# A change to a kernel

A Trainium2 kernel in Tile for eight cores. Each change is traced through the code before it is run; then its result is given, and at the end why.

## The inputs

From the reference program:

~~~python
kernel_name = 'mk_seq_postln_d1_jaxref_r4_69a562'
_drawn_inputs = setup_float32
def setup_float32(seed: int=0):
    np.random.seed(seed)
    _w = jnp.asarray
    def _L0_attn_setup():
        import jax, jax.numpy as jnp
        import numpy as np
        B, L, D = (2, 512, 256)
        H, HD = (16, 64)
        LD = 64
        key = jax.random.key(0)
        ks = jax.random.split(key, 6)
        s = lambda fan_in: 1.0 / np.sqrt(fan_in)
        x_bld = jax.random.normal(ks[0], (B, L, D), dtype=jnp.float32)
        Wq = jax.random.normal(ks[1], (D, H, HD), dtype=jnp.float32) * s(D)
        Wkv_down = jax.random.normal(ks[2], (D, LD), dtype=jnp.float32) * s(D)
        Wk_up = jax.random.normal(ks[3], (LD, H, HD), dtype=jnp.float32) * s(LD)
        Wv_up = jax.random.normal(ks[4], (LD, H, HD), dtype=jnp.float32) * s(LD)
        Wout = jax.random.normal(ks[5], (H, HD, D), dtype=jnp.float32) * s(H * HD)
        return {'x_bld': x_bld, 'Wq': Wq, 'Wkv_down': Wkv_down, 'Wk_up': Wk_up, 'Wv_up': Wv_up, 'Wout': Wout}
    _L0_attn_in = _L0_attn_setup()
    def _L0_ffn_setup():
        import math
        import jax, jax.numpy as jnp
        import numpy as np
        CAPACITY_FACTOR = 1.25
        key = jax.random.key(0)
        ks = jax.random.split(key, 5)
        B, S, H, F, E = (4, 1024, 256, 256, 32)
        scale_in = 1.0 / math.sqrt(H)
        scale_mid = 1.0 / math.sqrt(F)
        return {'x': jax.random.normal(ks[0], (B, S, H), dtype=jnp.float32), 'w_router': jax.random.normal(ks[1], (H, E), dtype=jnp.float32) * scale_in, 'w_gate': jax.random.normal(ks[2], (E, H, F), dtype=jnp.float32) * scale_in, 'w_up': jax.random.normal(ks[3], (E, H, F), dtype=jnp.float32) * scale_in, 'w_down': jax.random.normal(ks[4], (E, F, H), dtype=jnp.float32) * scale_mid}
    _L0_ffn_in = _L0_ffn_setup()
    _d = {'L0_attn_x_bld': _L0_attn_in['x_bld'], 'L0_attn_Wq': _L0_attn_in['Wq'], 'L0_attn_Wkv_down': _L0_attn_in['Wkv_down'], 'L0_attn_Wk_up': _L0_attn_in['Wk_up'], 'L0_attn_Wv_up': _L0_attn_in['Wv_up'], 'L0_attn_Wout': _L0_attn_in['Wout'], 'L0_ffn_w_router': _L0_ffn_in['w_router'], 'L0_ffn_w_gate': _L0_ffn_in['w_gate'], 'L0_ffn_w_up': _L0_ffn_in['w_up'], 'L0_ffn_w_down': _L0_ffn_in['w_down']}
    _x0 = _d['L0_attn_x_bld']
    _d['L0_attn_x_bld'] = jax.random.normal(jax.random.fold_in(jax.random.key(0), 1), (8, 1024, 256), dtype=_x0.dtype)
    del _x0
    return _d
def setup_float32(seed=0):
    import zlib
    import numpy as np
    out = dict(_drawn_inputs(seed))
    spreads = {}
    factors = {}
    for name, (base, spread) in spreads.items():
        noise = np.random.default_rng([zlib.crc32(name.encode()), seed]).standard_normal(out[name].shape)
        drawn = base * np.exp(spread * noise) if base else spread * noise
        out[name] = jnp.asarray(drawn.astype(out[name].dtype))
    for name, factor in factors.items():
        out[name] = (out[name] * factor).astype(out[name].dtype)
    return out
def setup_inputs():
    return {k: jnp.asarray(v).astype(jnp.bfloat16) for k, v in setup_float32(0).items()}
~~~

## The kernel

This version passes the check below.

~~~python
from collections import deque
import numpy as np
import concourse.bass as bass
import concourse.tile as tile
from concourse.libnrt import get_dma_mask_from_physical, logical_to_physical_core_id
from concourse.replica_groups import CoreAddress
from concourse import mybir
BF = mybir.dt.bfloat16
F16 = mybir.dt.float16
F32 = mybir.dt.float32
I32 = mybir.dt.int32
U32 = mybir.dt.uint32
ACT = mybir.ActivationFunctionType
ALU = mybir.AluOpType
AX = mybir.AxisListType
L, D, H, LD, E, F = 1024, 256, 16, 64, 32, 256
NP = H // 2
CAP = 320
S = 32
NJ = E * S // 128
EPS = 1e-5
GROUPS = [(0, 3), (3, 3), (6, 2)]
ALLC = [list(range(8))]
def input_shard_spec():
    return {"L0_attn_x_bld": (("core_a", "core_b", "hbm"), None, None)}
def kernel(tc, ins, outs):
    nc = tc.nc
    x = ins["L0_attn_x_bld"]
    Wq, Wkvd, Wku, Wvu, Wo = (ins["L0_attn_" + n] for n in ("Wq", "Wkv_down", "Wk_up", "Wv_up", "Wout"))
    Wr, Wg, Wu, Wd = (ins["L0_ffn_w_" + n] for n in ("router", "gate", "up", "down"))
    out = outs[0]
    with (
        tc.sbuf_pool(name="const", bufs=1) as cp,
        tc.sbuf_pool(name="work", bufs=2) as wp,
        tc.sbuf_pool(name="pp", bufs=10) as pp,
        tc.tile_pool(name="dram", bufs=1, space=bass.MemoryType.DRAM) as dp,
        tc.tile_pool(name="ps_s", bufs=5, space=bass.MemoryType.PSUM) as ps_s,
        tc.tile_pool(name="ps_y", bufs=1, space=bass.MemoryType.PSUM) as ps_y,
        tc.tile_pool(name="ps_m", bufs=2, space=bass.MemoryType.PSUM) as ps_m,
    ):
        xv = x[0].rearrange("(t p) d -> p t d", p=128)
        xt = [cp.tile([128, n, D], BF, name=f"xt{g}") for g, (_, n) in enumerate(GROUPS)]
        wqv = Wq.rearrange("(k p) h e -> p k (h e)", p=128)
        wqa = cp.tile([128, 2, 128], BF, name="wqa")
        wqb = cp.tile([128, 2, 384], BF, name="wqb")
        wqc = cp.tile([128, 2, 512], BF, name="wqc")
        wku = cp.tile([64, H * LD], BF, name="wku")
        wkv1 = cp.tile([128, 2, 64], BF, name="wkv1")
        wvu = cp.tile([64, H * LD], BF, name="wvu")
        wo = cp.tile([128, NP, D], BF, name="wo", tag="r")
        wr = cp.tile([128, 2, E], BF, name="wr")
        nc.sync.dma_start(xt[0][:], xv[:, 0:3, :])
        nc.scalar.dma_start(wqa[:], wqv[:, :, 0:128])
        nc.scalar.dma_start(wku[:], Wku.rearrange("c h e -> c (h e)"))
        nc.sync.dma_start(wkv1[:], Wkvd.rearrange("(k p) c -> p k c", p=128))
        nc.sync.dma_start(xt[1][:], xv[:, 3:6, :])
        nc.scalar.dma_start(wqb[:], wqv[:, :, 128:512])
        nc.sync.dma_start(xt[2][:], xv[:, 6:8, :])
        nc.sync.dma_start(wqc[:], wqv[:, :, 512:1024])
        nc.sync.dma_start(wvu[:], Wvu.rearrange("c h e -> c (h e)"))
        nc.sync.dma_start(wo[:], Wo.rearrange("(a b) e o -> (b e) a o", b=2))
        nc.sync.dma_start(wr[:], Wr.rearrange("(k p) e -> p k e", p=128))
        def wqs(p, k):
            if p == 0:
                return wqa[:, k, :]
            if p < 4:
                return wqb[:, k, (p - 1) * 128 : p * 128]
            return wqc[:, k, (p - 4) * 128 : (p - 3) * 128]
        ident = cp.tile([128, 128], BF, name="ident")
        nc.gpsimd.memset(ident[:], 0.0)
        nc.gpsimd.affine_select(ident[:], ident[:], [[-1, 128]], ALU.not_equal, 1.0, base=0, channel_multiplier=1)
        bd = cp.tile([128, NP, 128], BF, name="bd", tag="bd")
        nc.gpsimd.memset(bd[:], 0.0)
        wvT = cp.tile([128, NP, 128], BF, name="wvT")
        nc.gpsimd.memset(wvT[:], 0.0)
        tri = cp.tile([128, 128], BF, name="tri")
        nc.gpsimd.memset(tri[:], 1.0)
        nc.gpsimd.affine_select(tri[:], tri[:], [[1, 128]], ALU.is_gt, 0.0, base=0, channel_multiplier=-1)
        ones = cp.tile([128, 128], BF, name="ones")
        nc.gpsimd.memset(ones[:], 1.0)
        iot = cp.tile([128, E * S], F16, name="iot")
        nc.gpsimd.iota(iot[:], [[1, E * S]], base=0, channel_multiplier=0, allow_small_or_imprecise_dtypes=True)
        iof = cp.tile([128, E], F32, name="iof")
        nc.gpsimd.iota(iof[:], [[1, E]], base=0, channel_multiplier=0, allow_small_or_imprecise_dtypes=True)
        one0 = cp.tile([16, 128], F32, name="one0")
        nc.gpsimd.memset(one0[:], 0.0)
        nc.gpsimd.memset(one0[0:1, :], 1.0)
        zt = cp.tile([128, 1, D], BF, name="zt")
        nc.gpsimd.memset(zt[:], 0.0)
        wgu = cp.tile([128, E, 2, 2 * F], BF, name="wgu")
        wd = cp.tile([128, E, 2, D], BF, name="wd")
        xs = [dp.tile([E * S, D], BF, name=f"xs{g}") for g in range(2)]
        ys = [dp.tile([E * S, D], BF, name=f"ys{g}") for g in range(2)]
        for c in range(0, E, 4):
            nc.sync.dma_start(wgu[:, c : c + 4, :, 0:F], Wg[c : c + 4].rearrange("e (k p) f -> p e k f", p=128))
            nc.sync.dma_start(wgu[:, c : c + 4, :, F : 2 * F], Wu[c : c + 4].rearrange("e (k p) f -> p e k f", p=128))
            nc.sync.dma_start(wd[:, c : c + 4], Wd[c : c + 4].rearrange("e (k p) f -> p e k f", p=128))
            if c in (4, 8):
                nc.sync.dma_start(xs[c // 4 - 1][:].rearrange("(a p) d -> p a d", p=128), zt[:].broadcast_to([128, NJ, D]))
        pid = nc.sync.partition_id()
        below = nc.inline_tensor(np.tril(np.ones((8, 8), np.float32), -1), name="below_tab")
        rmask = cp.tile([16, 8], F32, name="rmask")
        nc.sync.dma_start(rmask[:], below[bass.ds(pid, 1), :].broadcast_to([16, 8]))
        load = {"a": 0.0, "v": 0.0}
        def vcopy(o, i):
            nc.vector.tensor_copy(o, i)
        def acopy(o, i):
            nc.scalar.activation(o, i, ACT.Copy)
        def evac(o, i):
            cols = int(np.prod(i.shape[1:]))
            a, v = cols / 1.2 + 51, cols / 0.96 + 65
            if load["a"] + a < load["v"] + v:
                load["a"] += a
                acopy(o, i)
            else:
                load["v"] += v
                vcopy(o, i)
        wkvd = cp.tile([128, 2, 128], BF, name="wkvd")
        xT = [cp.tile([128, 2, n * 128], BF, name=f"xT{g}") for g, (_, n) in enumerate(GROUPS)]
        latT = [cp.tile([128, n * 128], BF, name=f"latT{g}") for g, (_, n) in enumerate(GROUPS)]
        lat = [cp.tile([128, n, LD + 1], BF, name=f"lat{g}") for g, (_, n) in enumerate(GROUPS)]
        tile_of = {}
        for g, (t0, n) in enumerate(GROUPS):
            for t in range(n):
                tile_of[t0 + t] = (g, t)
        def prep_x(g, cpy):
            n = GROUPS[g][1]
            pt = ps_m.tile([128, 2, n * 128], BF, name="pxt", tag="m")
            for t in range(n):
                for k in range(2):
                    nc.tensor.transpose(pt[:, k, t * 128 : t * 128 + 128], xt[g][:, t, k * 128 : k * 128 + 128], ident[:])
            cpy(xT[g][:], pt[:])
        def prep_lat(g, cpy):
            n = GROUPS[g][1]
            pl = ps_m.tile([128, n * 128], F32, name="pl", tag="m")
            for k in range(2):
                nc.tensor.matmul(pl[:], wkvd[:, k, :], xT[g][:, k, :], start=k == 0, stop=k == 1)
            cpy(latT[g][:], pl[:])
            nc.vector.memset(lat[g][:, :, LD : LD + 1], 1.0)
            pn = ps_m.tile([128, n, LD], F32, name="pn", tag="m")
            for t in range(n):
                for k in range(2):
                    nc.tensor.matmul(pn[:, t, :], xT[g][:, k, t * 128 : t * 128 + 128], wkvd[:, k, 0:LD], start=k == 0, stop=k == 1)
            vcopy(lat[g][:, :, 0:LD], pn[:])
        wqT = cp.tile([128, NP, 256], BF, name="wqT", tag="wqT")
        wqf = [cp.tile([128, 2, 128], BF, name=f"wqf{p}") for p in range(NP)]
        def blockdiag(dst, src):
            pv = ps_m.tile([128, NP, 64], BF, name="pv", tag="m")
            for p in range(NP):
                nc.tensor.transpose(pv[:, p, :], src[:, p * 128 : p * 128 + 128], ident[0:64, 0:64])
            vcopy(dst[0:64, :, 0:64], pv[0:64])
            vcopy(dst[64:128, :, 64:128], pv[64:128])
        def fold_t(p0, p1, cpy):
            pq = ps_m.tile([128, p1 - p0, 256], BF, name="pq", tag="m")
            for p in range(p0, p1):
                for k in range(2):
                    nc.tensor.transpose(pq[:, p - p0, k * 128 : k * 128 + 128], wqs(p, k), ident[:])
            cpy(wqT[:, p0:p1, :], pq[:])
        def fold_q(p, cpy):
            pw = ps_m.tile([128, 2, 128], F32, name="pw", tag="m")
            for k in range(2):
                nc.tensor.matmul(pw[:, k, :], wqT[:, p, k * 128 : k * 128 + 128], bd[:, p, :], start=True, stop=True)
            cpy(wqf[p][:], pw[:])
        w2 = cp.tile([128, NP, D], BF, name="w2")
        def fold_out(p):
            pw = ps_m.tile([128, 2, D], F32, name="pw2", tag="m")
            for j in range(2):
                nc.tensor.matmul(pw[:, j, :], wvT[:, p + j, :], wo[:, p + j, :], start=True, stop=True)
            vcopy(w2[:, p : p + 2, :], pw[:])
        qTs = {}
        def proj(g, p):
            W = GROUPS[g][1] * 128
            pq = ps_m.tile([128, W], F32, name="pqp", tag="m")
            for k in range(2):
                nc.tensor.matmul(pq[:], wqf[p][:, k, :], xT[g][:, k, :], start=k == 0, stop=k == 1)
            qT = wp.tile([128, W], BF, name="qT", tag="qT", bufs=4)
            evac(qT[:], pq[:])
            qTs[g, p] = qT
        yns = [cp.tile([128, n, H * LD], BF, name=f"yn{g}", tag=f"yn{g % 2}") for g, (_, n) in enumerate(GROUPS)]
        rcs = cp.tile([128, len(GROUPS), NP, 6], F32, name="rcs")
        pys = {}
        def score(batch):
            tiles = []
            for segs in batch:
                ss = [ps_s.tile([128, 512], F32, name="s", tag="s") for _ in range(2)]
                for g, p, kt, q0, nq, o in segs:
                    kg, kk = tile_of[kt]
                    for h in range(2):
                        nc.tensor.matmul(
                            ss[h][:, o * 128 : (o + nq) * 128],
                            latT[kg][64 * h : 64 * h + 64, kk * 128 : kk * 128 + 128],
                            qTs[g, p][64 * h : 64 * h + 64, q0 * 128 : (q0 + nq) * 128],
                            start=True,
                            stop=True,
                        )
                tiles.append(ss)
            res = []
            for segs, ss in zip(batch, tiles):
                w = (segs[-1][5] + segs[-1][4]) * 128
                pts = []
                for h in range(2):
                    pt = pp.tile([128, 512], BF, name="pt", tag="p")
                    load["a"] += w / 1.2 + 51
                    nc.scalar.activation(pt[:, 0:w], ss[h][:, 0:w], ACT.Exp, scale=0.125)
                    dg = [o for g, p, kt, q0, nq, o in segs if kt == GROUPS[g][0] + q0]
                    while dg:
                        m = 1
                        while m < len(dg) and dg[m] == dg[0] + m:
                            m += 1
                        v = pt[:, dg[0] * 128 : (dg[0] + m) * 128].rearrange("p (m q) -> p m q", m=m)
                        nc.gpsimd.affine_select(v, v, [[0, m], [1, 128]], ALU.is_ge, 0.0, base=0, channel_multiplier=-1)
                        dg = dg[m:]
                    pts.append(pt)
                res.append((segs, pts))
            return res
        def pv_parts(batch):
            parts = []
            for segs, pts in batch:
                for sg in segs:
                    if not parts or parts[-1][0] != sg[:2]:
                        parts.append((sg[:2], []))
                    parts[-1][1].append((sg, pts))
            return parts
        def pv(part):
            (g, p), items = part
            t0, n = GROUPS[g]
            first = (g, p) not in pys
            if first:
                pys[g, p] = ps_y.tile([128, n, 2, LD + 1], F32, name="py", tag="y")
            py = pys[g, p]
            for (_, _, kt, q0, nq, o), pts in items:
                kg, kk = tile_of[kt]
                for h in range(2):
                    for qt in range(q0, q0 + nq):
                        nc.tensor.matmul(
                            py[:, qt, h, :],
                            pts[h][:, (o + qt - q0) * 128 : (o + qt - q0 + 1) * 128],
                            lat[kg][:, kk, :],
                            start=first,
                            stop=kt == max(0, t0 + qt - 1),
                            skip_group_check=True,
                        )
                        first = False
            sg = items[-1][0]
            if (g, p, sg[2], sg[3] + sg[4] - 1) in lastb:
                rc = rcs[:, g, p, 0 : 2 * n].rearrange("p (q h o) -> p q h o", h=2, o=1)
                with tc.high_priority():
                    nc.vector.reciprocal(rc, py[:, :, :, LD : LD + 1])
                    nc.vector.tensor_tensor(
                        yns[g][:, :, p * 128 : p * 128 + 128].rearrange("p q (h c) -> p q h c", h=2),
                        py[:, :, :, 0:LD],
                        rc.broadcast_to([128, n, 2, LD]),
                        ALU.mult,
                    )
                load["v"] += 102 + n * 128 / 0.96 + 70
                return p == NP - 1
            return False
        def rsqrt(var, n, tag):
            ve = wp.tile([128, n], F32, name="ve", tag=tag + "ve")
            nc.vector.tensor_scalar(ve[:], var, EPS, None, ALU.add)
            ti = wp.tile([128, n], I32, name="ti", tag=tag + "ti")
            nc.vector.tensor_scalar(ti[:], ve[:].bitcast(I32), 1, None, ALU.arith_shift_right)
            y = wp.tile([128, n], F32, name="y", tag=tag + "y")
            nc.vector.tensor_scalar(y[:].bitcast(I32), ti[:], -1.0, float(0x5F3759DF), ALU.mult, ALU.add)
            for _ in range(2):
                a = wp.tile([128, n], F32, name="a", tag=tag + "a")
                nc.vector.tensor_tensor(a[:], y[:], y[:], ALU.mult)
                nc.vector.scalar_tensor_tensor(a[:], a[:], -0.5, ve[:], ALU.mult, ALU.mult)
                y2 = wp.tile([128, n], F32, name="y2", tag=tag + "y")
                nc.vector.scalar_tensor_tensor(y2[:], a[:], 1.5, y[:], ALU.add, ALU.mult)
                y = y2
            return y
        def layernorm(r, n, o, tag):
            st = wp.tile([128, n, 6], F32, name="st", tag=tag + "st")
            mv = wp.tile([128, n, 2], F32, name="mv", tag=tag + "mv")
            for t in range(n):
                nc.vector.bn_stats(st[:, t, :], r[:, t, :])
                nc.vector.bn_aggr(mv[:, t, :], st[:, t, :])
            rs = rsqrt(mv[:, :, 1], n, tag)
            for t in range(n):
                nc.vector.tensor_scalar(o[:, t, :], r[:, t, :], mv[:, t, 0:1], rs[:, t : t + 1], ALU.subtract, ALU.mult)
        st_ = {}
        state = {"hold": 0, "tail": False}
        def post(g, tail):
            t0, n = GROUPS[g]
            c1 = acopy if tail else evac
            r = cp.tile([128, n, D], F32, name=f"r{g}", tag="r")
            for t in range(n):
                pyt = ps_m.tile([128, NP, 128], BF, name="pyt", tag="m")
                for p in range(NP):
                    nc.tensor.transpose(pyt[:, p, :], yns[g][:, t, p * 128 : p * 128 + 128], ident[:])
                yT = wp.tile([128, NP, 128], BF, name="yT", tag="yT")
                c1(yT[:], pyt[:])
                yield 520
                po = ps_m.tile([128, D], F32, name="po", tag="m")
                for p in range(NP):
                    nc.tensor.matmul(po[:], yT[:, p, :], w2[:, p, :], start=p == 0, stop=p == NP - 1)
                nc.vector.tensor_tensor(r[:, t, :], po[:], xt[g][:, t, :], ALU.add)
                yield 1050
            x1 = cp.tile([128, n, D], BF, name=f"x1{g}")
            layernorm(r, n, x1, "l1")
            yield -4
            x1T = cp.tile([128, 2, n * 128], BF, name=f"x1T{g}", tag="x1T")
            px = ps_m.tile([128, 2, n * 128], BF, name="px", tag="m")
            for t in range(n):
                for k in range(2):
                    nc.tensor.transpose(px[:, k, t * 128 : t * 128 + 128], x1[:, t, k * 128 : k * 128 + 128], ident[:])
            c1(x1T[:], px[:])
            yield 390
            pl = ps_m.tile([128, n, E], F32, name="plg", tag="m")
            for t in range(n):
                for k in range(2):
                    nc.tensor.matmul(pl[:, t, :], x1T[:, k, t * 128 : t * 128 + 128], wr[:, k, :], start=k == 0, stop=k == 1)
            lg = wp.tile([128, n, E], F32, name="lg", tag="lg")
            vcopy(lg[:], pl[:])
            mx = wp.tile([128, n, 8], F32, name="mx", tag="mx")
            ix = wp.tile([128, n, 8], U32, name="ix", tag="ix")
            for t in range(n):
                nc.vector.max(mx[:, t, :], lg[:, t, :])
                nc.vector.max_index(ix[:, t, :], mx[:, t, :], lg[:, t, :])
            ixf = wp.tile([128, n, 1], F32, name="ixf", tag="ixf")
            vcopy(ixf[:], ix[:, :, 0:1])
            oh = cp.tile([128, n, E], BF, name=f"oh{g}")
            nc.vector.tensor_tensor(
                oh[:], iof[:].unsqueeze(1).broadcast_to([128, n, E]), ixf[:].broadcast_to([128, n, E]), ALU.is_equal
            )
            yield -3
            pr = ps_m.tile([128, n + 1, E], F32, name="pr", tag="m")
            for t in range(n):
                for u in range(t):
                    nc.tensor.matmul(pr[:, t, :], ones[:], oh[:, u, :], start=u == 0, stop=False)
                nc.tensor.matmul(pr[:, t, :], tri[:], oh[:, t, :], start=t == 0, stop=True)
            for t in range(n):
                nc.tensor.matmul(pr[:, n, :], ones[:], oh[:, t, :], start=t == 0, stop=t == n - 1)
            cnt = cp.tile([128, E], F32, name=f"cnt{g}")
            vcopy(cnt[:], pr[:, n, :])
            tmp = wp.tile([128, n, E], F32, name="tmp", tag="tmp")
            nc.vector.tensor_tensor(tmp[:], pr[:, 0:n, :], oh[:], ALU.mult)
            rk = cp.tile([128, n, 1], F32, name=f"rk{g}")
            nc.vector.tensor_reduce(rk[:], tmp[:], AX.X, ALU.add)
            big = wp.tile([128, n, 1], F32, name="big", tag="big")
            nc.vector.tensor_scalar(big[:], rk[:], float(S), 1.0e6, ALU.is_ge, ALU.mult)
            nc.vector.tensor_tensor(big[:], big[:], rk[:], ALU.add)
            slf = cp.tile([128, n, 1], F32, name=f"slf{g}")
            nc.vector.scalar_tensor_tensor(slf[:], ixf[:], float(S), big[:], ALU.mult, ALU.add)
            lm = wp.tile([128, n, E], F32, name="lm", tag="lm")
            nc.vector.tensor_tensor(lm[:], lg[:], mx[:, :, 0:1].broadcast_to([128, n, E]), ALU.subtract)
            le = wp.tile([128, n, E], F32, name="le", tag="le")
            nc.scalar.activation(le[:], lm[:], ACT.Exp)
            st_[g] = dict(x1=x1, oh=oh, cnt=cnt, rk=rk, slf=slf, le=le)
        def gate(g):
            n = GROUPS[g][1]
            gs = wp.tile([128, n, 1], F32, name="gs", tag="gs")
            nc.vector.tensor_reduce(gs[:], st_[g]["le"][:], AX.X, ALU.add)
            gt = cp.tile([128, n, 1], F32, name=f"gt{g}")
            nc.vector.reciprocal(gt[:], gs[:])
            st_[g]["gt"] = gt
        def ffn(xsT, yl, silu=False):
            def up(j):
                if state["tail"]:
                    pg = ps_s.tile([128, 512], F32, name="pg", tag="s")
                else:
                    pg = ps_m.tile([128, 512], F32, name="pg", tag="m")
                for k in range(2):
                    for i in range(4):
                        nc.tensor.matmul(
                            pg[32 * i : 32 * i + 32, :],
                            xsT[:, k, j * 128 + i * S : j * 128 + (i + 1) * S],
                            wgu[:, 4 * j + i, k, :],
                            start=k == 0,
                            stop=k == 1,
                            skip_group_check=True,
                            tile_position=(0, 32 * i),
                        )
                load["a"] += 270
                load["v"] += 670
                th = wp.tile([128, F], BF, name="th", tag="th")
                h = wp.tile([128, F], BF, name="h", tag="h", bufs=4)
                if silu:
                    nc.scalar.activation(th[:], pg[:, 0:F], ACT.Silu)
                    nc.vector.tensor_tensor(h[:], th[:], pg[:, F : 2 * F], ALU.mult)
                else:
                    nc.scalar.activation(th[:], pg[:, 0:F], ACT.Tanh, scale=0.5)
                    sg = wp.tile([128, F], BF, name="sg", tag="sg")
                    nc.vector.scalar_tensor_tensor(sg[:], th[:], 1.0, pg[:, 0:F], ALU.add, ALU.mult)
                    nc.vector.scalar_tensor_tensor(h[:], sg[:], 0.5, pg[:, F : 2 * F], ALU.mult, ALU.mult)
                return h
            def tr(j, h):
                ph = ps_m.tile([128, 2, 128], BF, name="ph", tag="m")
                for f in range(2):
                    nc.tensor.transpose(ph[:, f, :], h[:, f * 128 : f * 128 + 128], ident[:])
                hT = wp.tile([128, 2, 128], BF, name="hT", tag="hT", bufs=3)
                (acopy if state["tail"] else evac)(hT[:], ph[:])
                return hT
            def down(j, hT):
                pd = ps_m.tile([128, D], F32, name="pd", tag="m")
                for f in range(2):
                    for i in range(4):
                        nc.tensor.matmul(
                            pd[32 * i : 32 * i + 32, :],
                            hT[:, f, i * S : i * S + S],
                            wd[:, 4 * j + i, f, :],
                            start=f == 0,
                            stop=f == 1,
                            skip_group_check=True,
                            tile_position=(0, 32 * i),
                        )
                (evac if not state["tail"] else acopy if j % 2 else vcopy)(yl[:, j, :], pd[:])
            hs, hTs = {}, {}
            for j in range(NJ + 4):
                if j < NJ:
                    hs[j] = up(j)
                if 0 <= j - 4 < NJ:
                    down(j - 4, hTs.pop(j - 4))
                yield 900
                if 0 <= j - 2 < NJ:
                    hTs[j - 2] = tr(j - 2, hs.pop(j - 2))
                    yield 150
        def moe_dma(g):
            n = GROUPS[g][1]
            x1, slf = st_[g]["x1"], st_[g]["slf"]
            sl = cp.tile([128, n], U32, name=f"sl{g}")
            vcopy(sl[:], slf[:, :, 0])
            gate(g)
            yield -1
            prev = []
            for t in range(n):
                sc = nc.gpsimd.indirect_dma_start(
                    out=xs[g][:],
                    out_offset=bass.IndirectOffsetOnAxis(ap=sl[:, t : t + 1], axis=0),
                    in_=x1[:, t, :],
                    in_offset=None,
                    bounds_check=E * S - 1,
                    oob_is_err=False,
                )
                for a in prev:
                    tc.declare_no_dep(sc.ins, a.ins, reason="distinct rows")
                prev.append(sc)
                yield -1
            xsl = cp.tile([128, NJ, D], BF, name=f"xsl{g}", tag="xsl")
            ld = nc.sync.dma_start(xsl[:], xs[g][:].rearrange("(a p) d -> p a d", p=128))
            for a in prev:
                tc.add_manual_dep(
                    ld.ins, a.ins.name, mybir.DependencyInfo(mybir.DependencyClass.Sync, mybir.DependencyReason.DATA), reason="scattered rows"
                )
            yield -6
            xsT = cp.tile([128, 2, E * S], BF, name=f"xsT{g}", tag="xsT")
            for a in range(0, NJ, 4):
                pz = ps_m.tile([128, 2, 512], BF, name="pz", tag="m")
                for i in range(4):
                    for k in range(2):
                        nc.tensor.transpose(pz[:, k, i * 128 : i * 128 + 128], xsl[:, a + i, k * 128 : k * 128 + 128], ident[:])
                evac(xsT[:, :, a * 128 : a * 128 + 512], pz[:])
                yield 520
            yl = cp.tile([128, NJ, D], BF, name=f"yl{g}", tag="yl")
            yield from ffn(xsT, yl)
            nc.sync.dma_start(ys[g][:].rearrange("(a p) d -> p a d", p=128), yl[:])
            og = cp.tile([128, n, D], BF, name=f"og{g}")
            nc.vector.memset(og[:], 0.0)
            yield -6
            for t in range(n):
                nc.gpsimd.indirect_dma_start(
                    out=og[:, t, :],
                    out_offset=None,
                    in_=ys[g][:],
                    in_offset=bass.IndirectOffsetOnAxis(ap=sl[:, t : t + 1], axis=0),
                    bounds_check=E * S - 1,
                    oob_is_err=False,
                )
            st_[g]["og"] = [og[:, t, :] for t in range(n)]
        def moe_pe(g):
            n = GROUPS[g][1]
            x1, slf = st_[g]["x1"], st_[g]["slf"]
            P = cp.tile([128, n, E * S], BF, name="P", tag="wqT")
            for t in range(n):
                nc.vector.tensor_scalar(P[:, t, :], iot[:], slf[:, t, :], None, ALU.is_equal)
            xsT = cp.tile([128, 2, E * S], BF, name="xsTp", tag="xsT")
            for c in range(2):
                for k in range(2):
                    px = ps_s.tile([128, 512], F32, name="pxs", tag="s")
                    for t in range(n):
                        nc.tensor.matmul(
                            px[:], x1[:, t, k * 128 : k * 128 + 128], P[:, t, c * 512 : c * 512 + 512], start=t == 0, stop=t == n - 1
                        )
                    (vcopy, acopy)[k](xsT[:, k, c * 512 : c * 512 + 512], px[:])
            PT = cp.tile([128, NJ, n * 128], BF, name="PT", tag="bd")
            for c in range(0, NJ, 4):
                pz = ps_m.tile([128, 4, n * 128], BF, name="pzt", tag="m")
                for j in range(4):
                    for t in range(n):
                        nc.tensor.transpose(pz[:, j, t * 128 : t * 128 + 128], P[:, t, (c + j) * 128 : (c + j + 1) * 128], ident[:])
                (vcopy, acopy)[c // 4](PT[:, c : c + 4, :], pz[:])
            yl = cp.tile([128, NJ, D], BF, name="ylp", tag="yl")
            for _ in ffn(xsT, yl, True):
                pass
            gate(g)
            po = ps_m.tile([128, n, D], F32, name="pog", tag="m")
            for t in range(n):
                for j in range(NJ):
                    nc.tensor.matmul(
                        po[:, t, :], PT[:, j, t * 128 : t * 128 + 128], yl[:, j, :], start=j == 0, stop=j == NJ - 1, skip_group_check=True
                    )
            st_[g]["og"] = [po[:, t, :] for t in range(n)]
        prep_x(0, vcopy)
        vcopy(wkvd[:, :, 0:64], wkv1[:])
        vcopy(wkvd[:, :, 64:128], wkv1[:])
        blockdiag(bd, wku)
        fold_t(0, 1, acopy)
        prep_lat(0, acopy)
        fold_q(0, vcopy)
        fold_t(1, 4, acopy)
        proj(0, 0)
        fold_q(1, vcopy)
        def setup():
            prep_x(1, evac)
            yield 400
            prep_lat(1, evac)
            yield 600
            prep_x(2, evac)
            yield 300
            prep_lat(2, evac)
            yield 400
            blockdiag(wvT, wvu)
            yield 300
            for p in range(0, NP, 2):
                fold_out(p)
                yield 280
        blocks, lastb = [], set()
        for g, (t0, n) in enumerate(GROUPS):
            for p in range(NP):
                blocks += [(g, p, t0 + q, q) for q in range(n)]
                blocks += [(g, p, kt, q) for kt in range(t0 + n) for q in range(max(0, kt - t0 + 1), n)]
                lastb.add(blocks[-1])
        t0s = [t0 for t0, _ in GROUPS]
        steps = []
        for i in range(0, len(blocks), 4):
            segs = []
            for o, (g, p, kt, q) in enumerate(blocks[i : i + 4]):
                if segs and segs[-1][:3] == (g, p, kt) and segs[-1][3] + segs[-1][4] == q and kt != t0s[g] + segs[-1][3]:
                    segs[-1] = segs[-1][:4] + (segs[-1][4] + 1, segs[-1][5])
                else:
                    segs.append((g, p, kt, q, 1, o))
            steps.append(segs)
        order = [(g, p) for g in range(len(GROUPS)) for p in range(NP)]
        need = {}
        for i, segs in enumerate(steps):
            for sg in segs:
                need.setdefault(sg[:2], i // 2)
        bg = deque([setup()])
        def run_bg():
            if state["hold"] > 0:
                state["hold"] -= 1
                return
            while bg:
                try:
                    c = next(bg[0])
                except StopIteration:
                    bg.popleft()
                    continue
                if c < 0:
                    state["hold"] = -c
                return
        done = []
        nproj, nfold = 2, 2
        proj(0, 1)
        ordered = tc.manual_schedule(engines={mybir.EngineType.PE, mybir.EngineType.Activation})
        ordered.__enter__()
        for b in range(len(steps) // 2 + 1):
            batch = steps[2 * b : 2 * b + 2]
            lo = max(0, 2 * b - 3)
            hi = max(0, 2 * b - 1) if batch else len(steps)
            parts = deque(pv_parts(done[lo:hi]))
            jobs = []
            while nfold < NP and need[order[nfold]] <= b + 2:
                jobs.append((fold_q, (nfold, evac)))
                nfold += 1
            if b == 0:
                jobs.append((fold_t, (4, 8, evac)))
            while nproj < len(order) and need[order[nproj]] <= b + 1:
                jobs.append((proj, order[nproj]))
                nproj += 1
            nfill = max(0, 3 - len(jobs))
            def do_part():
                part = parts.popleft()
                if pv(part) and part[0][0] < 2:
                    (bg.appendleft if part[0][0] else bg.append)(post(part[0][0], False))
                    bg.append(moe_dma(part[0][0]))
            def do_job():
                nonlocal nfill
                if jobs:
                    f, a = jobs.pop(0)
                    f(*a)
                elif nfill:
                    nfill -= 1
                    run_bg()
            if len(parts) > 1:
                do_part()
            if batch:
                done += score(batch)
            do_job()
            while parts:
                do_part()
                do_job()
            while jobs or nfill:
                do_job()
        ordered.__exit__(None, None, None)
        state["tail"] = True
        while 1 not in st_:
            for _ in bg.popleft():
                pass
        for _ in post(2, True):
            pass
        fos = []
        def accept(g, thr):
            n = GROUPS[g][1]
            d = st_[g]
            tmp = wp.tile([128, n, E], F32, name="tmp2", tag="tmp")
            nc.vector.tensor_tensor(tmp[:], d["oh"][:], thr[:].unsqueeze(1).broadcast_to([128, n, E]), ALU.mult)
            th = wp.tile([128, n, 1], F32, name="tht", tag="tht")
            nc.vector.tensor_reduce(th[:], tmp[:], AX.X, ALU.add)
            ac = cp.tile([128, n, 1], F32, name=f"ac{g}")
            nc.vector.tensor_tensor(ac[:], d["rk"][:], th[:], ALU.is_lt)
            nc.vector.tensor_tensor(ac[:], ac[:], d["gt"][:], ALU.mult)
            nc.vector.tensor_tensor(d["x1"][:], d["x1"][:], d["x1"][:], ALU.add)
            d["ac"] = ac
        def finalize(g):
            t0, n = GROUPS[g]
            d = st_[g]
            r2 = cp.tile([128, n, D], F32, name="r2", tag="r")
            for t in range(n):
                nc.vector.scalar_tensor_tensor(r2[:, t, :], d["og"][t], d["ac"][:, t, :], d["x1"][:, t, :], ALU.mult, ALU.add)
            fo = cp.tile([128, n, D], BF, name=f"fo{g}", tag=("xsl", "yn1", "yn0")[g])
            layernorm(r2, n, fo, "l2")
            nc.sync.dma_start(out[0].rearrange("(t p) d -> p t d", p=128)[:, t0 : t0 + n, :], fo[:])
            fos.append(fo)
        def send(cc):
            for arm in tc.SwitchCoreId([mybir.EngineType.Pool, mybir.EngineType.SP], n=128):
                me = arm.logical % 8
                phys = [logical_to_physical_core_id(arm.logical - me + r, arm.node_id_4) for r in range(8)]
                masks = [get_dma_mask_from_physical(phys[r], phys[0]) for r in range(8)]
                dst = CoreAddress.from_physical(phys[0])
                if me == 0:
                    cc.wait_entry_barrier(synchronizes=[])
                for g, (t0, n) in enumerate(GROUPS):
                    if me == 0:
                        cc.wait_inc(cc.sems[g], sum(m.bit_count() for m in masks[1:]), acquire=[allos[g][:]])
                        for r in range(1, 8):
                            nc.sync.dma_start(
                                out[r].rearrange("(t p) d -> p t d", p=128)[:, t0 : t0 + n, :],
                                allos[g][r].rearrange("p (t d) -> p t d", t=n),
                            )
                    else:
                        cc.remote_dma(
                            allos[g][me],
                            fos[g][:].rearrange("p t d -> p (t d)"),
                            remote_sem=cc.sems[g],
                            pid=dst.pnc,
                            routing_id=dst.rid,
                            dma_engine_mask=masks[me],
                        )
        mine = cp.tile([16, E], F32, name="mine")
        nc.vector.tensor_tensor(mine[:], st_[0]["cnt"][0:16, :], st_[1]["cnt"][0:16, :], ALU.add)
        nc.vector.tensor_tensor(mine[:], mine[:], st_[2]["cnt"][0:16, :], ALU.add)
        every = cp.tile([16, 8, E], F32, name="every")
        allos = [dp.tile([8, 128, n * D], BF, name=f"allo{g}") for g, (_, n) in enumerate(GROUPS)]
        with tc.collective(replica_groups=ALLC, shared_outs=[every[:]] + [a[:] for a in allos], sems=4) as cc:
            inc = cc.remote_dma_broadcast_einops(every[:], mine[:], remote_sem=cc.sems[3], repeat="R p f -> S p R f")
            cc.wait_inc(cc.sems[3], inc, acquire=[every[:]])
            for b in bg:
                for _ in b:
                    pass
            ev = wp.tile([16, 8, E], F32, name="ev", tag="ev")
            nc.vector.tensor_tensor(ev[:], every[:], rmask[:].unsqueeze(2).broadcast_to([16, 8, E]), ALU.mult)
            off = wp.tile([16, E], F32, name="off", tag="off")
            nc.vector.tensor_reduce(off[:], ev[:].rearrange("p r e -> p e r"), AX.X, ALU.add)
            po = ps_m.tile([128, E], F32, name="pof", tag="m")
            nc.tensor.matmul(po[:], one0[:], off[:], start=True, stop=True)
            thr = [cp.tile([128, E], F32, name=f"thr{g}") for g in range(3)]
            nc.vector.tensor_scalar(thr[0][:], po[:], -1.0, float(CAP), ALU.mult, ALU.add)
            for g in range(2):
                nc.vector.tensor_tensor(thr[g + 1][:], thr[g][:], st_[g]["cnt"][:], ALU.subtract)
                accept(g, thr[g])
                finalize(g)
            moe_pe(2)
            accept(2, thr[2])
            finalize(2)
            send(cc)
~~~

## The check

Each version is built for the chip and then run in the instruction-level simulator with its race detector on. The run must end, and the outputs must be finite and agree with the reference within bounds. A version can fail by a data race, a semaphore race, a deadlock, NaN or inf, wrong values, a read of memory that it has not written, or a refusal by the build. The simulator fills memory that was never written with NaN and refuses most reads of bytes that still belong to an earlier tile. Tile gives a tile its slot at its first write; tiles of one tag take their slots in the order in which the code first writes them, while other ready work may be reordered; a deadlock over slots is found when the kernel is built.

## Change 1, to the kernel above

~~~diff
--- before.py
+++ after.py
@@ -176,7 +176,8 @@
             qT = wp.tile([128, W], BF, name="qT", tag="qT", bufs=4)
             evac(qT[:], pq[:])
             qTs[g, p] = qT
-        yns = [cp.tile([128, n, H * LD], BF, name=f"yn{g}", tag=f"yn{g % 2}") for g, (_, n) in enumerate(GROUPS)]
+        yTs = [cp.tile([128, NP, n * 128], BF, name=f"yT{g}", tag=f"yn{g % 2}") for g, (_, n) in enumerate(GROUPS)]
+        yns = {}
         rcs = cp.tile([128, len(GROUPS), NP, 6], F32, name="rcs")
         pys = {}
         def score(batch):
@@ -221,6 +222,14 @@
                         parts.append((sg[:2], []))
                     parts[-1][1].append((sg, pts))
             return parts
+        newy = []
+        def ytr(g, p):
+            n = GROUPS[g][1]
+            yn = yns.pop((g, p))
+            pyt = ps_m.tile([128, n * 128], BF, name="pyt", tag="m")
+            for t in range(n):
+                nc.tensor.transpose(pyt[:, t * 128 : t * 128 + 128], yn[:, t, :], ident[:])
+            evac(yTs[g][:, p, :], pyt[:])
         def pv(part):
             (g, p), items = part
             t0, n = GROUPS[g]
@@ -244,10 +253,13 @@
             sg = items[-1][0]
             if (g, p, sg[2], sg[3] + sg[4] - 1) in lastb:
                 rc = rcs[:, g, p, 0 : 2 * n].rearrange("p (q h o) -> p q h o", h=2, o=1)
+                yn = wp.tile([128, n, 128], BF, name="yn", tag="yn", bufs=3)
+                yns[g, p] = yn
+                newy.append((g, p))
                 with tc.high_priority():
                     nc.vector.reciprocal(rc, py[:, :, :, LD : LD + 1])
                     nc.vector.tensor_tensor(
-                        yns[g][:, :, p * 128 : p * 128 + 128].rearrange("p q (h c) -> p q h c", h=2),
+                        yn[:].rearrange("p q (h c) -> p q h c", h=2),
                         py[:, :, :, 0:LD],
                         rc.broadcast_to([128, n, 2, LD]),
                         ALU.mult,
@@ -255,50 +267,46 @@
                 load["v"] += 102 + n * 128 / 0.96 + 70
                 return p == NP - 1
             return False
-        def rsqrt(var, n, tag):
+        def layernorm(r, n, o, tag, mv=None):
+            if mv is None:
+                st = wp.tile([128, n, 6], F32, name="st", tag=tag + "st")
+                mv = wp.tile([128, n, 2], F32, name="mv", tag=tag + "mv")
+                for t in range(n):
+                    nc.vector.bn_stats(st[:, t, :], r[:, t, :])
+                    nc.vector.bn_aggr(mv[:, t, :], st[:, t, :])
             ve = wp.tile([128, n], F32, name="ve", tag=tag + "ve")
-            nc.vector.tensor_scalar(ve[:], var, EPS, None, ALU.add)
+            nc.vector.tensor_scalar(ve[:], mv[:, :, 1], EPS, 256.0, ALU.add, ALU.mult)
             ti = wp.tile([128, n], I32, name="ti", tag=tag + "ti")
             nc.vector.tensor_scalar(ti[:], ve[:].bitcast(I32), 1, None, ALU.arith_shift_right)
             y = wp.tile([128, n], F32, name="y", tag=tag + "y")
             nc.vector.tensor_scalar(y[:].bitcast(I32), ti[:], -1.0, float(0x5F3759DF), ALU.mult, ALU.add)
-            for _ in range(2):
+            for c in (-3.0, -12.0):
                 a = wp.tile([128, n], F32, name="a", tag=tag + "a")
-                nc.vector.tensor_tensor(a[:], y[:], y[:], ALU.mult)
-                nc.vector.scalar_tensor_tensor(a[:], a[:], -0.5, ve[:], ALU.mult, ALU.mult)
+                for t in range(n):
+                    nc.vector.scalar_tensor_tensor(a[:, t : t + 1], y[:, t : t + 1], ve[:, t : t + 1], y[:, t : t + 1], ALU.mult, ALU.mult)
                 y2 = wp.tile([128, n], F32, name="y2", tag=tag + "y")
-                nc.vector.scalar_tensor_tensor(y2[:], a[:], 1.5, y[:], ALU.add, ALU.mult)
+                nc.vector.scalar_tensor_tensor(y2[:], a[:], c, y[:], ALU.add, ALU.mult)
                 y = y2
-            return y
-        def layernorm(r, n, o, tag):
-            st = wp.tile([128, n, 6], F32, name="st", tag=tag + "st")
-            mv = wp.tile([128, n, 2], F32, name="mv", tag=tag + "mv")
-            for t in range(n):
-                nc.vector.bn_stats(st[:, t, :], r[:, t, :])
-                nc.vector.bn_aggr(mv[:, t, :], st[:, t, :])
-            rs = rsqrt(mv[:, :, 1], n, tag)
-            for t in range(n):
-                nc.vector.tensor_scalar(o[:, t, :], r[:, t, :], mv[:, t, 0:1], rs[:, t : t + 1], ALU.subtract, ALU.mult)
+            for t in range(n):
+                nc.vector.tensor_scalar(o[:, t, :], r[:, t, :], mv[:, t, 0:1], y[:, t : t + 1], ALU.subtract, ALU.mult)
         st_ = {}
-        state = {"hold": 0, "tail": False}
+        state = {"turn": 0, "tail": False}
         def post(g, tail):
             t0, n = GROUPS[g]
             c1 = acopy if tail else evac
             r = cp.tile([128, n, D], F32, name=f"r{g}", tag="r")
-            for t in range(n):
-                pyt = ps_m.tile([128, NP, 128], BF, name="pyt", tag="m")
-                for p in range(NP):
-                    nc.tensor.transpose(pyt[:, p, :], yns[g][:, t, p * 128 : p * 128 + 128], ident[:])
-                yT = wp.tile([128, NP, 128], BF, name="yT", tag="yT")
-                c1(yT[:], pyt[:])
-                yield 520
+            st = wp.tile([128, n, 6], F32, name="st", tag="l1st")
+            mv = wp.tile([128, n, 2], F32, name="mv", tag="l1mv")
+            for t in range(n):
                 po = ps_m.tile([128, D], F32, name="po", tag="m")
                 for p in range(NP):
-                    nc.tensor.matmul(po[:], yT[:, p, :], w2[:, p, :], start=p == 0, stop=p == NP - 1)
+                    nc.tensor.matmul(po[:], yTs[g][:, p, t * 128 : t * 128 + 128], w2[:, p, :], start=p == 0, stop=p == NP - 1)
                 nc.vector.tensor_tensor(r[:, t, :], po[:], xt[g][:, t, :], ALU.add)
+                nc.vector.bn_stats(st[:, t, :], r[:, t, :])
+                nc.vector.bn_aggr(mv[:, t, :], st[:, t, :])
                 yield 1050
             x1 = cp.tile([128, n, D], BF, name=f"x1{g}")
-            layernorm(r, n, x1, "l1")
+            layernorm(r, n, x1, "l1", mv)
             yield -4
             x1T = cp.tile([128, 2, n * 128], BF, name=f"x1T{g}", tag="x1T")
             px = ps_m.tile([128, 2, n * 128], BF, name="px", tag="m")
@@ -376,7 +384,7 @@
                 load["v"] += 670
                 th = wp.tile([128, F], BF, name="th", tag="th")
                 h = wp.tile([128, F], BF, name="h", tag="h", bufs=4)
-                if silu:
+                if silu or (silu is None and state["tail"]):
                     nc.scalar.activation(th[:], pg[:, 0:F], ACT.Silu)
                     nc.vector.tensor_tensor(h[:], th[:], pg[:, F : 2 * F], ALU.mult)
                 else:
@@ -418,6 +426,8 @@
                     yield 150
         def moe_dma(g):
             n = GROUPS[g][1]
+            while g not in st_:
+                yield 0
             x1, slf = st_[g]["x1"], st_[g]["slf"]
             sl = cp.tile([128, n], U32, name=f"sl{g}")
             vcopy(sl[:], slf[:, :, 0])
@@ -453,7 +463,7 @@
                 evac(xsT[:, :, a * 128 : a * 128 + 512], pz[:])
                 yield 520
             yl = cp.tile([128, NJ, D], BF, name=f"yl{g}", tag="yl")
-            yield from ffn(xsT, yl)
+            yield from ffn(xsT, yl, None)
             nc.sync.dma_start(ys[g][:].rearrange("(a p) d -> p a d", p=128), yl[:])
             og = cp.tile([128, n, D], BF, name=f"og{g}")
             nc.vector.memset(og[:], 0.0)
@@ -547,19 +557,26 @@
             for sg in segs:
                 need.setdefault(sg[:2], i // 2)
         bg = deque([setup()])
+        holds = {}
         def run_bg():
-            if state["hold"] > 0:
-                state["hold"] -= 1
-                return
-            while bg:
-                try:
-                    c = next(bg[0])
-                except StopIteration:
-                    bg.popleft()
-                    continue
-                if c < 0:
-                    state["hold"] = -c
-                return
+            for i in (0, 1):
+                k = (state["turn"] + i) % 2
+                while k < len(bg):
+                    gen = bg[k]
+                    if holds.get(id(gen), 0) > 0:
+                        holds[id(gen)] -= 1
+                        break
+                    try:
+                        c = next(gen)
+                    except StopIteration:
+                        del bg[k]
+                        continue
+                    if c == 0:
+                        break
+                    if c < 0:
+                        holds[id(gen)] = -c
+                    state["turn"] = 1 - k
+                    return
         done = []
         nproj, nfold = 2, 2
         proj(0, 1)
@@ -576,6 +593,8 @@
                 nfold += 1
             if b == 0:
                 jobs.append((fold_t, (4, 8, evac)))
+            while newy:
+                jobs.append((ytr, newy.pop(0)))
             while nproj < len(order) and need[order[nproj]] <= b + 1:
                 jobs.append((proj, order[nproj]))
                 nproj += 1
@@ -583,6 +602,8 @@
             def do_part():
                 part = parts.popleft()
                 if pv(part) and part[0][0] < 2:
+                    while newy:
+                        ytr(*newy.pop(0))
                     (bg.appendleft if part[0][0] else bg.append)(post(part[0][0], False))
                     bg.append(moe_dma(part[0][0]))
             def do_job():
@@ -608,6 +629,8 @@
         while 1 not in st_:
             for _ in bg.popleft():
                 pass
+        while newy:
+            ytr(*newy.pop(0))
         for _ in post(2, True):
             pass
         fos = []
@@ -633,15 +656,16 @@
             layernorm(r2, n, fo, "l2")
             nc.sync.dma_start(out[0].rearrange("(t p) d -> p t d", p=128)[:, t0 : t0 + n, :], fo[:])
             fos.append(fo)
-        def send(cc):
+        def send(cc, gs):
             for arm in tc.SwitchCoreId([mybir.EngineType.Pool, mybir.EngineType.SP], n=128):
                 me = arm.logical % 8
                 phys = [logical_to_physical_core_id(arm.logical - me + r, arm.node_id_4) for r in range(8)]
                 masks = [get_dma_mask_from_physical(phys[r], phys[0]) for r in range(8)]
                 dst = CoreAddress.from_physical(phys[0])
-                if me == 0:
+                if me == 0 and gs[0] == 0:
                     cc.wait_entry_barrier(synchronizes=[])
-                for g, (t0, n) in enumerate(GROUPS):
+                for g in gs:
+                    t0, n = GROUPS[g]
                     if me == 0:
                         cc.wait_inc(cc.sems[g], sum(m.bit_count() for m in masks[1:]), acquire=[allos[g][:]])
                         for r in range(1, 8):
@@ -684,4 +708,4 @@
             moe_pe(2)
             accept(2, thr[2])
             finalize(2)
-            send(cc)
+            send(cc, [0, 1, 2])
~~~

### Trace

1. The diff, in order.
   - `yns` (three tiles, tags `yn0`/`yn1`) becomes `yTs` of shape [128, NP, n*128] under the same tags, and `yns` becomes a dict.
   - `newy` and `ytr` are new. `ytr` does n transposes into `pyt` (ps_m, tag `m`) and an evac into `yTs[g][:, p, :]`.
   - `pv` writes a per-head `yn` (wp, tag `yn`, 3 slots).
   - `rsqrt` is folded into `layernorm`, with factor 256 and constants -3 and -12.
   - `post` loses its transposes, reads `yTs`, and takes the statistics per tile.
   - `ffn` accepts `silu=None`; `moe_dma` yields 0 until `st_[g]` exists.
   - `run_bg` alternates between `bg[0]` and `bg[1]` with per-generator holds.
   - `ytr` calls enter `jobs`, with flushes before `post`.
   - `send(cc, gs)` is called once with all three groups.

2. Space. `yT0` is 8*384*2 = 6144 bytes per partition, and the old `yn0` was 3*1024*2 = 6144. The new `yn` is 3*768 = 2304 bytes, and the old `yT` (2*2048 = 4096) is gone. `pyt` is at most 768 bytes, so it fits one bank. The total shrinks.

3. Newton arithmetic. `ve` = 256(v+eps), and Y estimates rsqrt(ve). The first pass gives (Y²ve-3)Y, which is -2 times the refined Y1. In the second pass a = 4·Y1²·ve, so (a-12)(-2·Y1) = -8·Y1(Y1²ve-3), or 16 times the refined value. 16·rsqrt(256v) = rsqrt(v), so the result is right. The operands are [128,1] SBUF scalars of F32, the form that VectorE takes. Tag `y` sees three tiles in two slots, and the third is first written after the first has had its last reader.

4. Head ends in group 0. A head has 6 blocks and a step has 4, so heads 0..7 end in steps 1, 2, 4, 5, 7, 8, 10, 11. Loop b consumes steps 2b-3 and 2b-2. Ends fall as: b=2 heads 0 and 1; b=3 head 2; b=4 head 3; b=5 heads 4 and 5; b=6 head 6; b=7 head 7. Can `yn` need a fourth slot too early? At b=3, heads 0 and 1 are outstanding and head 2 makes three. Then come `fold_q(7)`, head 3's partial pv (which needs no `yn`), `ytr(0,0)` and `ytr(0,1)`. b=6 has the same shape. Three slots suffice.

5. Fill slots. `nfill = max(0, 3 - len(jobs))`, and `ytr` now counts as a job. `need` for group 0 heads 2..7 is 1, 2, 3, 3, 4, 5; for (1,0), (1,1), (1,2) it is 6, 7, 9.
   - b=0: fold_q 2 and 3, fold_t, proj 2: 4 jobs, no fill.
   - b=1: fold_q 4 and 5, proj 3: none.
   - b=2: fold_q 6, proj 4 and 5: none.
   - b=3: fold_q 7, ytr 0 and 1, proj 6: none.
   - b=4: ytr 2, proj 7: one fill, running `prep_x(1, evac)`.
   - b=5: ytr 3, proj(1,0), which reads the `xT[1]` traced in b=4: one fill, `prep_lat(1, evac)`.
   - b=6: ytr 4 and 5, proj(1,1): none. Its scores use `latT[1]`, traced in b=5.

   So `setup` has made two of its nine advances when b=7 begins. `prep_x(2)`, `prep_lat(2)`, `blockdiag(wvT, wvu)` and all four `fold_out` calls remain.

6. b=7. Parts are head (0,7) and head (1,0). `if len(parts) > 1: do_part()` finishes (0,7), flushes `ytr(0,7)`, and makes bg = [setup, post(0), moe_dma(0)]. Jobs are [ytr(0,6)], so nfill = 2. The score follows, then `ytr(0,6)`, then the part of (1,0), then `run_bg()`.

7. Which generator does that call advance? The earlier two calls found one generator at k=0 and executed `state["turn"] = 1 - k`, leaving turn = 1. Now `k = (state["turn"] + i) % 2` is 1 and `len(bg)` is 3, so `gen = bg[1]` is post(0). The old `run_bg` touched only `bg[0]`, so post(0) could not start before `setup` ended; that ordering has been removed.

8. What post(0) touches. Its first advance traces `nc.tensor.matmul(po[:], yTs[g][:, p, t * 128 : t * 128 + 128], w2[:, p, :], ...)`. The only writer of `w2` is `vcopy(w2[:, p : p + 2, :], pw[:])` in `fold_out`, which has not been traced. So `w2` is read before any write, and before it has a slot.

9. The same advance writes `r[:, t, :]`, the first write of `r0`. It has `tag="r"` in `cp` with bufs=1, and `wo` has `tag="r"` too. `wo` holds the slot from its load. Its readers are the matmuls `wo[:, p + j, :]` in `fold_out`, all traced later. So the add into `r0` must wait for the release of `wo`, which waits for those later matmuls.

10. Can PE reach them? The loop is inside `tc.manual_schedule(engines={PE, Activation})`, which this trace takes as holding PE to written order. `po` occupies one of the two `m` slots until the add into `r0` has read it. The next fill in b=7 has turn = 0 and runs `prep_x(2)`, which takes the other slot. In b=8, `proj(1,2)` (need 9 <= 9) or the preceding job needs a further `m` slot, and tiles of one tag take slots in written order. That slot is `po`'s. The PE instruction waits for `po`, `po` for the add, the add for `wo`'s slot, and `wo` for `fold_out` matmuls behind it on PE. The cycle closes. VectorE reordering does not break it: the add has no slot and the release lies on PE.

11. Remaining places. `moe_dma` yields 0 while `g not in st_`, and the `c == 0` branch breaks out, so it is not advanced early. `silu=None` with `state["tail"]` picks Silu, the same function as the tanh form. `send` with gs = [0, 1, 2] keeps the entry barrier and the waits for three groups. None of these adds a fault.

12. Weighing. Two faults come from one cause: post(0) overtaking `setup` at b=7. The read of unwritten `w2` would appear when the matmul runs; the slot cycle through tag `r` stops scheduling while the kernel is built. The cycle does not depend on timing, since PE order is fixed by the text, and it is met before any simulation. The expected failure is a deadlock, with a read of unwritten `w2` as the nearest alternative.

Verdict before the run: it deadlocks (chance of passing: 3 in 100).

### Result

The version deadlocked.

~~~text
concourse.bass_interp.DeadlockException: Deadlock detected!
Tile r0_791 (needed by I-803, InstTensorTensor from kernel.py::304) is waiting for a slot of tag 'r' of pool 'const' (bufs=1); all of that tag's slots are held by wo_123.
Tile pl_869 (needed by I-870, InstMatmult from kernel.py::137) is waiting for a slot of tag 'm' of pool 'ps_m' (bufs=2); all of that tag's slots are held by po_794, po_857.
If the tiles on a line above must be live at the same time, raise bufs= for their tag or give some of them another tag.
Core 0, ins I-804, InstBNStats from kernel.py::305 deadlocked waiting for instruction I-803, InstTensorTensor from kernel.py::304 to complete in instruction I-804
Core 0, ins I-805, InstBNStatsAggregate from kernel.py::306 deadlocked waiting for instruction I-804, InstBNStats from kernel.py::305 to complete in instruction I-805
Core 0, ins I-867, InstBNStats from kernel.py::305 deadlocked waiting for instruction I-866, InstTensorTensor from kernel.py::304 to complete in instruction I-867
Core 0, ins I-868, InstBNStatsAggregate from kernel.py::306 deadlocked waiting for instruction I-867, InstBNStats from kernel.py::305 to complete in instruction I-868
Core 0, ins I-871, InstMatmult from kernel.py::137 deadlocked waiting for instruction I-870, InstMatmult from kernel.py::137 to start in instruction I-871
Core 0, ins I-872, InstTensorCopy from kernel.py::106 deadlocked waiting for instruction I-871, InstMatmult from kernel.py::137 to complete in instruction I-872
Core 0, ins I-875, InstMatmult from kernel.py::143 deadlocked waiting for instruction I-871, InstMatmult from kernel.py::137 to start in instruction I-875
Core 0, ins I-875, InstMatmult from kernel.py::143 deadlocked waiting for instruction I-870, InstMatmult from kernel.py::137 to start in instruction I-875
Core 0, ins I-876, InstMatmult from kernel.py::143 deadlocked waiting for instruction I-875, InstMatmult from
~~~

## Trying a fix

Steps 7, 9 and 10 found it: `run_bg` starts post(0) before `setup` ends, so r0_791 waits for wo_123. Here po_794 and po_857 hold both `m` slots, and pl_869 of `prep_lat(2)` waits. `post` needs a gate on `setup`; moe_dma(1), likewise able to overtake moe_dma(0), gets one too.

~~~diff
--- before.py
+++ after.py
@@ -291,8 +291,10 @@
                 nc.vector.tensor_scalar(o[:, t, :], r[:, t, :], mv[:, t, 0:1], y[:, t : t + 1], ALU.subtract, ALU.mult)
         st_ = {}
-        state = {"turn": 0, "tail": False}
+        state = {"turn": 0, "tail": False, "w2": False}
         def post(g, tail):
             t0, n = GROUPS[g]
             c1 = acopy if tail else evac
+            while not state["w2"]:
+                yield 0
             r = cp.tile([128, n, D], F32, name=f"r{g}", tag="r")
             st = wp.tile([128, n, 6], F32, name="st", tag="l1st")
@@ -448,4 +450,6 @@
                 prev.append(sc)
                 yield -1
+            while g and "og" not in st_[g - 1]:
+                yield 0
             xsl = cp.tile([128, NJ, D], BF, name=f"xsl{g}", tag="xsl")
             ld = nc.sync.dma_start(xsl[:], xs[g][:].rearrange("(a p) d -> p a d", p=128))
@@ -536,4 +540,5 @@
                 fold_out(p)
                 yield 280
+            state["w2"] = True
         blocks, lastb = [], set()
         for g, (t0, n) in enumerate(GROUPS):
~~~

`post` yields 0 until `setup` ends, so every `fold_out` is traced before `w2` is read or `r0` needs the slot of `wo`. `setup` makes its ninth advance in b=9 and ends in b=10; post(0) follows and finishes in b=17, before group 1 ends in b=22. The gates add no tile. moe_dma(0) precedes moe_dma(1) in the drain, so neither gate should spin. A hidden fault elsewhere in the interleaving is the remaining risk. Chance of passing: 87 in 100.

The patched version passed the check.

The pass confirms that gating `post` on the end of `setup` removes the deadlock; the patched version was not run on a chip. The second gate adds more order than needed. "likewise able to overtake moe_dma(0)" is false here: by the counts, moe_dma(1) would trace only its load in b=35, after the transposes of moe_dma(0). With the gate it is traced only after the first `ffn`. No run tested the second gate alone.

## Why change 1 failed

The rule comes from the message: the first write of a tile waits until a single-slot tag's holder has had its last use. `wo` is last used by the four `fold_out` calls that end `setup()`. Before the change `run_bg` advanced only `bg[0]`, so `setup` ended before `post(0)` began. That order also put the writes of `w2` before its reads, and the gate on `post` restores both.

On a chip. The build stops while the instructions are being ordered, so no program exists and nothing reaches a chip.

The trace in hindsight. The forecast of a deadlock was right, by the right cause. Steps 5 to 10 decided it. Recounted, head ends, `need` values, fills, bytes and the Newton factors agree.

Step 10 is false where it says of the further slot needed by `proj(1,2)` or the preceding job "That slot is `po`'s". `proj(1,2)` is written before the second `po` and took the slot that `prep_x(2)` gave back. The two `po` tiles hold both slots only afterwards, and the tile left waiting belongs to `prep_lat(2)`. The cycle stands.

The second fault, `w2` read before its write (step 8), never reached a run. The Newton, `silu` and `send` doubts close with that version's pass.

To carry over. When a change to a hand-written interleaver lets one generator overtake another, list each tag whose slots they share, with how many it has, and each buffer that one fills for the other, and run the turn counter by hand to the first overtaking.
